# Extra zero-fills of the softmax rescale factors and the overflow SiLU buffer, with re-based counts on two semaphores

A Trainium2 kernel in raw Bass, reviewed for correctness before it was run.

## The reference

~~~python
import numpy as np
import jax
import jax.numpy as jnp
def _softmax(x, axis=-1):
    return jax.nn.softmax(x, axis=axis)
def _gelu(x):
    return jax.nn.gelu(x, approximate=True)
def _silu(x):
    return jax.nn.silu(x)
def _sigmoid(x):
    return jax.nn.sigmoid(x)
def _layernorm(x, axis=-1, eps=1e-05):
    m = jnp.mean(x, axis=axis, keepdims=True)
    v = jnp.var(x, axis=axis, keepdims=True)
    return (x - m) / jnp.sqrt(v + eps)
def _scatter_add(tgt, idx, src, axis=0):
    return tgt.at[idx].add(src)
def _segment_sum(src, seg, n):
    return jax.ops.segment_sum(src, seg, n)
kernel_name = 'mk_perceiver_d1_seqx_r4_5efe26'
def setup_inputs(seed: int=0):
    np.random.seed(seed)
    _w = jnp.asarray
    def _rec_inputs():
        import jax
        import jax.numpy as jnp
        _rk = jax.random.key(seed)
        x = -0.000125 + 0.9999 * jax.random.normal(jax.random.fold_in(_rk, 1), (1, 256, 512), jnp.float32)
        _lenS = 256 - jax.random.randint(jax.random.fold_in(_rk, 7), (1,), 0, max(1, 256 // 4) + 1, jnp.int32)
        _lenS2 = 4096 - jax.random.randint(jax.random.fold_in(_rk, 8), (1,), 0, max(1, 4096 // 4) + 1, jnp.int32)
        _ctx_2048P = jax.random.normal(jax.random.fold_in(_rk, 11), (1, 16, 512), jnp.float32)
        _ctx_2048c = jax.random.dirichlet(jax.random.fold_in(_rk, 511), 0.3 * jnp.ones((16,), jnp.float32), (1, 4096))
        _ctx_2048t = jnp.einsum('bsk,bkd->bsd', _ctx_2048c, _ctx_2048P)
        _ctx_2048t = _ctx_2048t * jax.lax.rsqrt(jnp.mean(jnp.square(_ctx_2048t)) + 1e-12) * 0.953939
        ctx_2048 = -0.000514642 + 1.00011 * (_ctx_2048t + 0.3 * jax.random.normal(jax.random.fold_in(_rk, 611), (1, 4096, 512), jnp.float32))
        _validS = jnp.arange(256)[None, :] < _lenS[:, None]
        _validS2 = jnp.arange(4096)[None, :] < _lenS2[:, None]
        _causal = jnp.tril(jnp.ones((256, 256), dtype=bool))
        mask_BxS2_bk0 = jnp.logical_not(jnp.broadcast_to(_validS2[:, :], (1, 4096)))
        return (x, ctx_2048, mask_BxS2_bk0)
    x, ctx_2048, mask_BxS2_bk0 = _rec_inputs()
    def _L0_xattn_setup():
        import jax, jax.numpy as jnp
        import numpy as np
        key = jax.random.key(seed)
        k1, k2, k3 = jax.random.split(key, 3)
        B, S, D, M = (8, 512, 512, 128)
        hidden_states = jax.random.normal(k1, (B, S, D), dtype=jnp.float32)
        memory_tokens = jax.random.normal(k2, (B, M, D), dtype=jnp.float32)
        memory_mask = jax.random.randint(k3, (B, M), 0, 2).astype(jnp.bool_)
        return {'hidden_states': hidden_states, 'memory_tokens': memory_tokens, 'memory_mask': memory_mask}
    _L0_xattn_all = _L0_xattn_setup()
    _L0_xattn_in = {k: v for k, v in _L0_xattn_all.items() if k in ()}
    del _L0_xattn_all
    def _L0_attn_setup():
        import jax, jax.numpy as jnp
        import numpy as np
        NUM_HEADS = 16
        ROPE_BASE = 10000.0
        QK_GAIN_INIT = 12.0
        EPS = 1e-06
        ROPE_MASK = jnp.asarray(np.tile([1.0, 0.0], NUM_HEADS // 2), dtype=jnp.float32)
        def _rope_cos_sin(seqlen, head_dim, dtype):
            half = head_dim // 2
            inv_freq = ROPE_BASE ** (-jnp.arange(0, half, dtype=jnp.float32) / half)
            theta = jnp.arange(seqlen, dtype=jnp.float32)[:, None] * inv_freq[None, :]
            return (jnp.cos(theta).astype(dtype), jnp.sin(theta).astype(dtype))
        def _apply_rope(t, cos, sin):
            d2 = t.shape[-1] // 2
            t1, t2 = (t[..., :d2], t[..., d2:])
            c = cos[None, :, None, :]
            s = sin[None, :, None, :]
            return jnp.concatenate([t1 * c - t2 * s, t1 * s + t2 * c], axis=-1)
        def _unit_norm(t):
            return t * jax.lax.rsqrt(jnp.sum(t * t, axis=-1, keepdims=True) + EPS)
        key = jax.random.key(seed)
        k0, k1, k2 = jax.random.split(key, 3)
        B, S, Dm = (2, 512, 512)
        x = jax.random.normal(k0, (B, S, Dm), dtype=jnp.float32)
        w_qkv = jax.random.normal(k1, (Dm, 3 * Dm), dtype=jnp.float32) * Dm ** (-0.5)
        w_out = jax.random.normal(k2, (Dm, Dm), dtype=jnp.float32) * Dm ** (-0.5)
        q_gain = jnp.full((NUM_HEADS,), QK_GAIN_INIT, dtype=jnp.float32)
        return {'x': x, 'w_qkv': w_qkv, 'w_out': w_out, 'q_gain': q_gain}
    _L0_attn_all = _L0_attn_setup()
    _L0_attn_in = {k: v for k, v in _L0_attn_all.items() if k in ('w_qkv', 'w_out', 'q_gain')}
    del _L0_attn_all
    def _L0_ffn_setup():
        import jax, jax.numpy as jnp
        import numpy as np
        B, S, H, I, E, K = (2, 256, 512, 192, 64, 8)
        key = jax.random.key(seed)
        ks = jax.random.split(key, 5)
        lecun = lambda k, shape, fan_in: jax.random.normal(k, shape, jnp.float32) / np.sqrt(fan_in).astype(np.float32)
        return {'hidden_states': jax.random.normal(ks[0], (B, S, H), jnp.float32), 'gate_w': lecun(ks[1], (H, E), H), 'gate_proj_w': lecun(ks[2], (E, H, I), H), 'up_proj_w': lecun(ks[3], (E, H, I), H), 'down_proj_w': lecun(ks[4], (E, I, H), I)}
    _L0_ffn_all = _L0_ffn_setup()
    _L0_ffn_in = {k: v for k, v in _L0_ffn_all.items() if k in ('gate_w', 'gate_proj_w', 'up_proj_w', 'down_proj_w')}
    del _L0_ffn_all
    return {'x': x, 'ctx_2048': ctx_2048, 'mask_BxS2_bk0': mask_BxS2_bk0, 'L0_attn_w_qkv': _L0_attn_in['w_qkv'], 'L0_attn_w_out': _L0_attn_in['w_out'], 'L0_attn_q_gain': _L0_attn_in['q_gain'], 'L0_ffn_gate_w': _L0_ffn_in['gate_w'], 'L0_ffn_gate_proj_w': _L0_ffn_in['gate_proj_w'], 'L0_ffn_up_proj_w': _L0_ffn_in['up_proj_w'], 'L0_ffn_down_proj_w': _L0_ffn_in['down_proj_w']}
def reference(x, ctx_2048, mask_BxS2_bk0, L0_attn_w_qkv, L0_attn_w_out, L0_attn_q_gain, L0_ffn_gate_w, L0_ffn_gate_proj_w, L0_ffn_up_proj_w, L0_ffn_down_proj_w):
    import jax
    import jax.numpy as jnp
    def _L0_xattn_ref(hidden_states, memory_tokens, memory_mask):
        import jax, jax.numpy as jnp
        import numpy as np
        B, S, D = hidden_states.shape
        scale = 1.0 / jnp.sqrt(jnp.asarray(D, hidden_states.dtype))
        scores = jnp.einsum('bsd,bmd->bsm', hidden_states, memory_tokens) * scale
        neg_inf = jnp.asarray(-1e+30, scores.dtype)
        scores = jnp.where(memory_mask[:, None, :], scores, neg_inf)
        attn = jax.nn.softmax(scores, axis=-1)
        readout = jnp.einsum('bsm,bmd->bsd', attn, memory_tokens)
        valid_b = jnp.any(memory_mask, axis=-1)
        out = jnp.where(valid_b[:, None, None], readout, jnp.zeros_like(readout))
        return out
    def _L0_attn_ref(x, w_qkv, w_out, q_gain):
        import jax, jax.numpy as jnp
        import numpy as np
        NUM_HEADS = 16
        ROPE_BASE = 10000.0
        QK_GAIN_INIT = 12.0
        EPS = 1e-06
        ROPE_MASK = jnp.asarray(np.tile([1.0, 0.0], NUM_HEADS // 2), dtype=jnp.float32)
        def _rope_cos_sin(seqlen, head_dim, dtype):
            half = head_dim // 2
            inv_freq = ROPE_BASE ** (-jnp.arange(0, half, dtype=jnp.float32) / half)
            theta = jnp.arange(seqlen, dtype=jnp.float32)[:, None] * inv_freq[None, :]
            return (jnp.cos(theta).astype(dtype), jnp.sin(theta).astype(dtype))
        def _apply_rope(t, cos, sin):
            d2 = t.shape[-1] // 2
            t1, t2 = (t[..., :d2], t[..., d2:])
            c = cos[None, :, None, :]
            s = sin[None, :, None, :]
            return jnp.concatenate([t1 * c - t2 * s, t1 * s + t2 * c], axis=-1)
        def _unit_norm(t):
            return t * jax.lax.rsqrt(jnp.sum(t * t, axis=-1, keepdims=True) + EPS)
        B, S, Dm = x.shape
        H = NUM_HEADS
        D = Dm // H
        qkv = (x @ w_qkv).reshape(B, S, 3, H, D)
        q, k, v = (qkv[:, :, 0], qkv[:, :, 1], qkv[:, :, 2])
        q = _unit_norm(q)
        k = _unit_norm(k)
        cos, sin = _rope_cos_sin(S, D, x.dtype)
        m = ROPE_MASK[None, None, :, None]
        q = m * _apply_rope(q, cos, sin) + (1.0 - m) * q
        k = m * _apply_rope(k, cos, sin) + (1.0 - m) * k
        logits = jnp.einsum('bshd,bthd->bhst', q, k) * q_gain[None, :, None, None]
        causal = jnp.tril(jnp.ones((S, S), dtype=bool))
        logits = jnp.where(causal[None, None], logits, jnp.finfo(logits.dtype).min)
        attn = jax.nn.softmax(logits, axis=-1)
        y = jnp.einsum('bhst,bthd->bshd', attn, v).reshape(B, S, Dm)
        return y @ w_out
    def _L0_ffn_ref(hidden_states, gate_w, gate_proj_w, up_proj_w, down_proj_w):
        import jax, jax.numpy as jnp
        import numpy as np
        B, S, H, I, E, K = (2, 256, 512, 192, 64, 8)
        b, s, h = hidden_states.shape
        x = hidden_states.reshape(-1, h)
        router_logits = x @ gate_w
        routing_weights, selected = jax.lax.top_k(router_logits, K)
        routing_weights = jax.nn.softmax(routing_weights, axis=-1)
        flat_sel = selected.reshape(-1)
        order = jnp.argsort(flat_sel)
        hidden_sorted = jnp.repeat(x, K, axis=0)[order]
        group_sizes = jnp.zeros((E,), jnp.int32).at[flat_sel].add(1)
        gate = jax.lax.ragged_dot(hidden_sorted, gate_proj_w, group_sizes)
        up = jax.lax.ragged_dot(hidden_sorted, up_proj_w, group_sizes)
        down = jax.lax.ragged_dot(jax.nn.silu(gate) * up, down_proj_w, group_sizes)
        unsort = jnp.argsort(order)
        out = down[unsort].reshape(-1, K, h)
        out = jnp.sum(out * routing_weights[..., None], axis=1)
        return out.reshape(b, s, h)
    x = x + _L0_xattn_ref(_layernorm(x, axis=-1), ctx_2048, mask_BxS2_bk0)
    x = x + _L0_attn_ref(_layernorm(x, axis=-1), L0_attn_w_qkv, L0_attn_w_out, L0_attn_q_gain)
    x = x + _L0_ffn_ref(_layernorm(x, axis=-1), L0_ffn_gate_w, L0_ffn_gate_proj_w, L0_ffn_up_proj_w, L0_ffn_down_proj_w)
    return x
_drawn_inputs = setup_inputs
def setup_inputs(seed=0):
    import zlib
    import numpy as np
    out = dict(_drawn_inputs(seed))
    spreads = {'L0_attn_q_gain': (12.0, 0.2)}
    factors = {}
    for name, (base, spread) in spreads.items():
        noise = np.random.default_rng([zlib.crc32(name.encode()), seed]).standard_normal(out[name].shape)
        drawn = base * np.exp(spread * noise) if base else spread * noise
        out[name] = jnp.asarray(drawn.astype(out[name].dtype))
    for name, factor in factors.items():
        out[name] = (out[name] * factor).astype(out[name].dtype)
    return out
~~~

## The kernel before

This version passed the check below.

Parts that the change does not touch are left out, as marked.

~~~python
import numpy as np
import concourse.bass as bass
from concourse import mybir
from contextlib import ExitStack
F32 = mybir.dt.float32
BF16 = mybir.dt.bfloat16
F16 = mybir.dt.float16
I32 = mybir.dt.int32
U8 = mybir.dt.uint8
ALU = mybir.AluOpType
ACT = mybir.ActivationFunctionType
AX = mybir.AxisListType
P = 128
TOK, D = 256, 512
TH = TOK // P
DC = D // P
MEM = 4096
GRP = 512
NG = MEM // GRP
KC = GRP // P
HEADS, HD = 16, 32
HG = 4
EXP_N, TOPK, INTER = 64, 8, 192
TAIL = INTER - P
SLOTS = TOK * TOPK
BLK = 64
RING = 8
EPS_LN, EPS_UNIT = 1e-5, 1e-6
XSCALE = float(1.0 / np.sqrt(np.float32(D)))
BIG = 1e30
LOWEST = -3.0e38
def perceiver(nc, x, ctxm, mask, w_qkv, w_out, q_gain, gate_w, gate_proj, up_proj, down_proj,
              rope_cs, out):
    es = ExitStack()
    with es:
        def sb(name, shape, dt=F32):
            return es.enter_context(nc.sbuf_tensor(name, shape, dt))
        def sem(name):
            return es.enter_context(nc.semaphore(name))
        psum = es.enter_context(nc.psum_tensor("psum", [P, 8, 512], F32))
# ... lines 41 to 70 left out
        SLOT_W = 2 * DC * INTER + 2 * D
        ring = sb("ring", [P, RING, SLOT_W])
        XA_W = 13 * 1024
        arena = ring[:, :, :].rearrange("p r n -> p (r n)")[:, RING * SLOT_W - XA_W:]
        RING_FREE = (RING * SLOT_W - XA_W) // SLOT_W
# ... lines 76 to 100 left out
        nbias = sb("nbias", [P, TH])
        alpha = sb("alpha", [P, TH])
        r_sum = sb("r_sum", [P, TH])
        l_run = sb("l_run", [P, TH])
# ... lines 105 to 119 left out
        PAD = SLOTS + BLK
# ... lines 121 to 163 left out
        blocks = sb("blocks", [1, EXP_N], I32)
        silu = sb("silu", [P, 3, 2, BLK])
        hid = sb("hid", [P, 3, 2, BLK])
        s_x = sem("x_loaded")
# ... lines 168 to 192 left out
        s_o = sem("readout_in_psum")
        s_oc = sem("readout_added")
        s_x1 = sem("x1_ready")
        s_out = sem("out_stored")
# ... lines 197 to 252 left out
        s_y = sem("expert_out_in_psum")
        s_yc = sem("expert_out_copied")
        s_ogu = sem("more_gate_up_in_psum")
        s_osi = sem("more_silu_ready")
        s_oh = sem("more_hidden_ready")
        s_oy = sem("more_out_in_psum")
        s_oyc = sem("more_out_copied")
        s_ct = sem("outputs_transposed_in_psum")
        s_cta = sem("outputs_copied_act")
        s_ctd = sem("outputs_copied_dve")
        s_mm = sem("outputs_mixed")
        s_fin = sem("result_ready")
        block = es.enter_context(nc.Block())
        QK_BANKS = (6, 7, 0, 1)
        PT_BANKS = (6, 7, 0)
        def bounded(at):
            return at.with_bounds(min_val=0, max_val=SLOTS)
        class Chain:
            def __init__(self, eng, s, base=0):
                self.eng, self.s, self.base, self.n = eng, s, base, 0
            def step(self, ins, wait=True):
                self.n += 1
                ins.then_inc(self.s, 1)
                if wait:
                    self.wait()
            def wait(self):
                self.eng.wait_ge(self.s, self.base + self.n)
        ctx_rows = ctxm[0].rearrange("(g c p) d -> g p c d", g=NG, p=P)
        @block.sync
        def _(sp):
            sp.dma_start(mask_u8[:, :], mask[0].rearrange("(g n) -> g n", g=NG)).then_inc(s_mask, 16)
            sp.dma_start(x_sb[:, :, :], x[0].rearrange("(h p) d -> p h d", p=P)).then_inc(s_x, 16)
            sp.wait_ge(s_plan, 1)
            n = sp.value_load(plan[0:1, 15:16], min_val=1, max_val=NG)
            g = sp.value_load(plan[0:1, 0:1], min_val=0, max_val=NG - 1)
            sp.dma_start(ctx_k, ctx_rows[g]).then_inc(s_ck, 16)
            with sp.Fori(0, n) as i:
                gv = sp.value_load(plan[0:1, bass.ds(i, 1)], min_val=0, max_val=NG - 1)
                sp.wait_ge(s_oc, 2 * i)
                sp.dma_start(ctx_v[:, bass.ds(i % 2, 1)], ctx_rows[gv]).then_inc(s_cv, 16)
                gk = sp.value_load(plan[0:1, bass.ds(i + 1, 1)], min_val=0, max_val=NG - 1)
                sp.wait_ge(s_t, DC * (i + 1))
                sp.dma_start(ctx_k, ctx_rows[gk]).then_inc(s_ck, 16)
            def load_expert(e, r):
                slot = ring[:, r, :]
                half = DC * INTER
                gu = slot[:, 0:2 * half].rearrange("p (c n) -> p c n", c=DC)
                for dst, src in ((gu[:, :, 0:INTER], gate_proj[e].rearrange("(p c) n -> p c n", c=DC)),
                                 (gu[:, :, INTER:], up_proj[e].rearrange("(p c) n -> p c n", c=DC)),
                                 (slot[0:TAIL, 2 * half:2 * half + D], down_proj[e, TAIL:2 * TAIL, :]),
                                 (slot[TAIL:P, 2 * half:2 * half + D], down_proj[e, 0:TAIL, :]),
                                 (slot[TAIL:P, 2 * half + D:], down_proj[e, P:INTER, :])):
                    sp.dma_start(dst, src).then_inc(s_w[r], 16)
            for r in range(RING):
                if r == RING_FREE:
                    sp.wait_ge(s_x1, 2)
                load_expert(r, r)
            with sp.Fori(1, EXP_N // RING) as lap:
                for r in range(RING):
                    sp.wait_ge(s_y, lap * RING - RING + r + 1)
                    load_expert(lap * RING + r, r)
            for h in range(TH):
                sp.wait_ge(s_fin, h + 1)
                sp.dma_start(out[0, h * P:(h + 1) * P, :], x_sb[:, h]).then_inc(s_out, 16)
            sp.wait_ge(s_out, 32)
        @block.gpsimd
        def _(pool):
            ch = Chain(pool, s_gpc)
            ch.step(pool.memset(ident[:, :], 0.0), wait=False)
            ch.step(pool.memset(ones_b[:, :], 1.0), wait=False)
            ch.step(pool.memset(ident_b[:, :], 0.0), wait=False)
            ch.step(pool.memset(causal_b[:, :, :], 0.0), wait=False)
            ch.step(pool.memset(same_b[:, :, :], 0.0), wait=False)
            ch.step(pool.memset(before_b[:, :, :], 1.0), wait=False)
            ch.step(pool.memset(later_b[:, :, :], 1.0), wait=True)
            pool.affine_select(out=ident[:, :], in_=ident[:, :], compare_op=ALU.not_equal, fill=1.0,
                               base=0, pattern=[[-1, P]], channel_multiplier=1).then_inc(s_const, 1)
# ... lines 330 to 347 left out
            for r in range(RING):
                if r == RING_FREE:
                    pool.wait_ge(s_x1, 2)
                pool.memset(ring[0:TAIL, r, SLOT_W - D:], 0.0).then_inc(s_zero, 1)
            pool.memset(hid[0:TAIL, :, 1], 0.0).then_inc(s_zero, 1)
        def inverse_root(dve, ch, y, v, t):
            yi, vi = y.bitcast(I32), v.bitcast(I32)
            ch.step(dve.tensor_scalar(yi, vi, 1, None, ALU.logical_shift_right))
            ch.step(dve.tensor_scalar(yi, yi, -1.0, float(0x5F3759DF), ALU.mult, ALU.add))
            for _ in range(3):
                ch.step(dve.tensor_tensor(t, y, y, ALU.mult))
                ch.step(dve.scalar_tensor_tensor(t, t, -0.5, v, ALU.mult, ALU.mult))
                ch.step(dve.scalar_tensor_tensor(y, t, 1.5, y, ALU.add, ALU.mult))
        def layer_norm(dve, ch):
            for h in range(TH):
                ch.step(dve.bn_stats(stats[:, h, :], x_sb[:, h, :]), wait=False)
            ch.wait()
            for h in range(TH):
                ch.step(dve.bn_aggr(meanvar[:, h, :], stats[:, h, :]), wait=False)
            ch.wait()
            ch.step(dve.tensor_scalar(var_eps[:, :], meanvar[:, :, 1], EPS_LN, None, ALU.add))
            inverse_root(dve, ch, rstd[:, :], var_eps[:, :], root_t[:, :])
            for h in range(TH):
                dve.tensor_scalar(xn[:, h, :], x_sb[:, h, :], meanvar[:, h, 0:1], rstd[:, h:h + 1],
                                  ALU.subtract, ALU.mult).then_inc(s_xn, 1)
        def transpose_xn(pe, banks):
            for c in range(DC):
                for h in range(TH):
                    last = pe.transpose(banks[c // 2][:, (c % 2) * TOK + h * P:(c % 2) * TOK + (h + 1) * P],
                                        xn[:, h, c::DC], ident[:, :])
                if c % 2:
                    last.then_inc(s_xnt, 1)
        def copy_xnT(dve, done, b):
            for j in range(2):
                dve.wait_ge(s_xnt, done + j + 1)
                dve.tensor_copy(xnT[:, 2 * j:2 * j + 2, :],
                                bank[b + j].rearrange("p (c t) -> p c t", c=2)).then_inc(s_xnT, 1)
        @block.vector
        def _(dve):
            ch = Chain(dve, s_dve)
            for h in range(TH):
                dve.memset(o_acc[:, h], 0.0).then_inc(s_oc, 1)
            ch.step(dve.memset(l_run[:, :], 0.0), wait=False)
            ch.step(dve.memset(m_run[:, :], LOWEST), wait=False)
            dve.wait_ge(s_const, 4)
            ch.step(dve.tensor_copy(col_b[:, :], col_i[0:NG, :]), wait=False)
            dve.wait_ge(s_mask, 16)
            ch.step(dve.tensor_reduce(flag[:, :], mask_u8[:, :], AX.X, ALU.max))
            dve.tensor_copy(flag_b[:, :], flag[:, :]).then_inc(s_flag, 1)
            ch.step(dve.tensor_scalar(bias8[:, :], mask_u8[:, :], 1.0, BIG, ALU.subtract, ALU.mult))
            dve.wait_ge(s_pos, 1)
            ch.step(dve.tensor_scalar(pick[:, :], row8[:, :], bank[7][0:NG, 0:1], flag[:, :],
                                      ALU.is_equal, ALU.mult))
            dve.tensor_copy(pick_b[:, :], pick[:, :]).then_inc(s_pick, 1)
            ch.step(dve.tensor_scalar(any_valid[:, :], bank[7][:, 1:2], 1.0, None, ALU.min), wait=False)
            ch.step(dve.memset(plan[:, :], 0))
            dve.wait_ge(s_list, 1)
            ch.step(dve.tensor_copy(plan[0:1, 0:NG], bank[6][0:1, 0:NG]), wait=False)
            dve.tensor_scalar(plan[0:1, 15:16], bank[7][0:1, 1:2], 1.0, None, ALU.max).then_inc(s_plan, 1)
            dve.wait_ge(s_x, 16)
            layer_norm(dve, ch)
            copy_xnT(dve, 0, 4)
            def copy_ctxT(k):
                for c in (2, 3):
                    dve.wait_ge(s_t, DC * k + c + 1)
                    dve.tensor_copy(ctxT[:, c, :], bank[c][:, :]).then_inc(s_td, 1)
            dve.wait_ge(s_plan, 1)
            n = dve.value_load(plan[0:1, 15:16], min_val=1, max_val=NG)
            copy_ctxT(0)
            STEPS = 10
            with dve.Fori(0, n) as i:
                lc = Chain(dve, s_dvl, base=i * STEPS)
                dve.tensor_scalar(bias_g[:, :], bias8[:, :], pick[:, bass.ds(i, 1)], None, ALU.mult).then_inc(s_bias, 1)
                for h in range(TH):
                    hs = slice(h, h + 1)
                    dve.wait_ge(s_s, 2 * i + h + 1)
                    lc.step(dve.tensor_reduce(m_grp[:, hs], bank[4 + h][:, :], AX.X, ALU.max))
                    lc.step(dve.tensor_tensor(m_new[:, hs], m_run[:, hs], m_grp[:, hs], ALU.max))
                    lc.step(dve.tensor_tensor(m_diff[:, hs], m_run[:, hs], m_new[:, hs], ALU.subtract), wait=False)
                    dve.tensor_scalar(nbias[:, hs], m_new[:, hs], -XSCALE, None, ALU.mult).then_inc(s_nb, 1)
                    lc.wait()
                    lc.step(dve.tensor_copy(m_run[:, hs], m_new[:, hs]), wait=False)
                copy_ctxT(i + 1)
                for h in range(TH):
                    dve.wait_ge(s_pt, 2 * i + h + 1)
                    dve.tensor_copy(probsT[:, h], bank[6 + h][:, :].rearrange("p (k t) -> p k t", k=KC)).then_inc(s_ptc, 1)
                for h in range(TH):
                    hs = slice(h, h + 1)
                    dve.wait_ge(s_al, 2 * i + h + 1)
                    dve.wait_ge(s_p, 2 * i + h + 1)
                    lc.step(dve.scalar_tensor_tensor(l_run[:, hs], l_run[:, hs], alpha[:, hs], r_sum[:, hs],
                                                     ALU.mult, ALU.add), wait=False)
                    dve.wait_ge(s_o, 2 * i + h + 1)
                    dve.scalar_tensor_tensor(o_acc[:, h], o_acc[:, h], alpha[:, hs], bank[4 + h][:, :],
                                             ALU.mult, ALU.add).then_inc(s_oc, 1)
                lc.wait()
                assert lc.n == STEPS, lc.n
            dve.wait_ge(s_oc, 2 * n + 2)
            dve.wait_ge(s_ta, 2 * n + 2)
            ch.step(dve.reciprocal(o_scale[:, :], l_run[:, :]))
            ch.step(dve.tensor_scalar(o_scale[:, :], o_scale[:, :], any_valid[:, :], None, ALU.mult))
            for h in range(TH):
                dve.scalar_tensor_tensor(x_sb[:, h], o_acc[:, h], o_scale[:, h:h + 1], x_sb[:, h],
                                         ALU.mult, ALU.add).then_inc(s_x1, 1)
            dve.wait_ge(s_x1, 2)
            layer_norm(dve, ch)
            copy_xnT(dve, 2, 6)
            dve.wait_ge(s_small, 32)
            for h in range(TH):
                dve.wait_ge(s_sq, 2 * h + 2)
                ch.step(dve.tensor_reduce(head_ss[:, h], squares[:, h].rearrange("p (a d) -> p a d", d=HD), AX.X, ALU.add))
                ch.step(dve.tensor_scalar(head_ss[:, h], head_ss[:, h], EPS_UNIT, None, ALU.add))
                inverse_root(dve, ch, head_r[:, h], head_ss[:, h], head_t[:, h])
                ch.step(dve.tensor_tensor(head_r[:, h, 0:HEADS], head_r[:, h, 0:HEADS], gain_sb[:, :], ALU.mult))
                for j in range(2):
                    ch.step(dve.tensor_tensor(
                        qk_n[:, h, j * D:(j + 1) * D].rearrange("p (a d) -> p a d", d=HD),
                        bank[3 * h + j].rearrange("p (a d) -> p a d", d=HD),
                        head_r[:, h, j * HEADS:(j + 1) * HEADS].unsqueeze(2).to_broadcast([P, HEADS, HD]),
                        ALU.mult), wait=False)
                ch.wait()
                even = qk_n[:, h].rearrange("p (a d) -> p a d", d=2 * HD)
                t1, t2 = even[:, :, 0:HD // 2], even[:, :, HD // 2:HD]
                cos = cs_sb[:, h, 0, :].unsqueeze(1).to_broadcast([P, HEADS, HD // 2])
                sin = cs_sb[:, h, 1, :].unsqueeze(1).to_broadcast([P, HEADS, HD // 2])
                parts = [rot[:, n].rearrange("p (a d) -> p a d", d=HD // 2) for n in range(4)]
                for dst, t, f in zip(parts, (t1, t2, t1, t2), (cos, sin, sin, cos)):
                    ch.step(dve.tensor_tensor(dst, t, f, ALU.mult), wait=False)
                ch.wait()
                ch.step(dve.tensor_tensor(t1, parts[0], parts[1], ALU.subtract), wait=False)
                dve.tensor_tensor(t2, parts[2], parts[3], ALU.add).then_inc(s_rot, 1)
                ch.wait()
            for g in (1, 3):
                dve.wait_ge(s_qkp, g + 1)
                dve.tensor_copy(qkT[:, g, :], bank[QK_BANKS[g]]).then_inc(s_qkd, 1)
            def row_max(g):
# ... lines 484 to 543 left out
            dve.wait_ge(s_first, 1)
            ch.step(dve.tensor_scalar(first1[:, :], bank[2][:, 1:2], 1.0, None, ALU.add))
            ch.step(dve.tensor_tensor(last1[:, :], first1[:, :], bank[2][:, 0:1], ALU.add), wait=False)
            dve.wait_ge(s_cT, 1)
            ch.step(dve.scalar_tensor_tensor(slotT, bank[1][:, 0:TOK], first1[:, :], chosenT, ALU.add, ALU.mult))
            ch.step(dve.tensor_scalar(digits[0:EXP_N], slotT[0:EXP_N], BLK - 1, None, ALU.bitwise_and), wait=False)
            ch.step(dve.tensor_scalar(digits[EXP_N:P], slotT[EXP_N:P], -BLK, None, ALU.bitwise_and))
            dve.tensor_copy(digits_b, digits).then_inc(s_dig, 1)
            for q in range(4):
                cols = slice(q * 512, (q + 1) * 512)
                ch.step(dve.tensor_scalar(owner[:, cols], slot1_row[:, cols], first1[:, :], None, ALU.is_ge))
                dve.scalar_tensor_tensor(owner[:, cols], slot1_row[:, cols], last1[:, :], owner[:, cols],
                                         ALU.is_lt, ALU.mult).then_inc(s_own, 1)
                for h in range(TH):
                    dve.wait_ge(s_sl, TH * q + h + 1)
                    dve.tensor_tensor(pick_t[:, h, cols], bank[4 + 2 * (q % 2) + h], slot1_row[:, cols], ALU.is_equal).then_inc(s_pk, 1)
                if q:
                    continue
                ch.step(dve.tensor_scalar(cnt_i[:, :], bank[2][0:1, EXP_N:2 * EXP_N], float(BLK - 1), None, ALU.add))
                ch.step(dve.tensor_scalar(cnt_i[:, :], cnt_i[:, :], -BLK, None, ALU.bitwise_and))
                ch.step(dve.tensor_scalar(cnt_i[:, :], cnt_i[:, :], float(BLK), float(4096 // BLK), ALU.max, ALU.mult))
                dve.tensor_tensor(blocks[:, :], cnt_i[:, :], bank[2][0:1, 2 * EXP_N:3 * EXP_N], ALU.add).then_inc(s_blk, 1)
            dve.wait_ge(s_rwc, 1)
            ch.step(dve.tensor_copy(rwT_a, rwT))
            ch.step(dve.tensor_tensor(rwT_r, rwT, rwT_a, ALU.subtract))
            ch.step(dve.tensor_copy(rwT_b, rwT_r))
            ch.step(dve.memset(rwT_c, 0.0))
            ch.step(dve.tensor_tensor(rwT_c[0:EXP_N], rwT_r[0:EXP_N], rwT_b[0:EXP_N], ALU.subtract), wait=False)
            ch.step(dve.tensor_copy(rwT_ab[0:EXP_N], rwT_a[0:EXP_N]), wait=False)
            dve.tensor_copy(rwT_ab[EXP_N:P], rwT_b[EXP_N:P]).then_inc(s_rp, 1)
            ch.wait()
            for c in range(SLOTS // P):
                dve.wait_ge(s_mw, c + 1)
                dve.scalar_tensor_tensor(mixT[:, c], bank[4 + c % 4][:, 0:TOK], slot1_col[:, c:c + 1], mix_w[:, c % 2],
                                         ALU.is_equal, ALU.mult).then_inc(s_mix, 1)
            ch.step(dve.memset(xgT[:, :, SLOTS:PAD], 0.0))
            for n in range(2):
                dve.memset(silu[TAIL:P, n], 0.0).then_inc(s_yc, 1)
            for n in range(2):
                dve.memset(hid[TAIL:P, n], 0.0).then_inc(s_h, 1)
            more = dve.alloc_register("dve_more")
            dve.reg_mov(more, 0)
            def hidden(b, gu):
                dve.tensor_tensor(hid[0:TAIL, b, 0], silu[0:TAIL, b, 0], gu[0:TAIL, 2 * BLK:3 * BLK], ALU.mult)
                return dve.tensor_tensor(hid[TAIL:P, b], silu[TAIL:P, b],
                                         gu[TAIL:P, BLK:3 * BLK].rearrange("p (k s) -> p k s", k=2), ALU.mult)
            with dve.Fori(0, EXP_N // RING) as lap:
                for r in range(RING):
                    e = lap * RING + r
                    row = dve.value_load(blocks[0:1, bass.ds(e, 1)], min_val=4096, max_val=4096 * 4 + SLOTS)
                    dve.wait_ge(s_si, e + 1)
                    dve.wait_ge(s_yc, e + 1)
                    hidden(r % 2, bank[r % 2]).then_inc(s_h, 1)
                    nblk = row >> 12
                    with dve.If(nblk > 1):
                        with dve.Fori(1, nblk):
                            v = dve.snap(more)
                            dve.wait_ge(s_osi, v + 1)
                            hidden(2, bank[4]).then_inc(s_oh, 1)
                            dve.reg_add(more, more, 1)
            for c in range(SLOTS // P):
                if c % 2:
                    dve.wait_ge(s_ct, c + 1)
                    dve.tensor_copy(xn[:, 1], bank[7]).then_inc(s_ctd, 1)
            for h in range(TH):
                dve.wait_ge(s_mm, h + 1)
                dve.tensor_tensor(x_sb[:, h], x_sb[:, h], bank[4 + h], ALU.add).then_inc(s_fin, 1)
        @block.scalar
        def _(act):
            act.dma_start(cs_sb[:, :, :, :], rope_cs.rearrange("(h p) a d -> p h a d", p=P)).then_inc(s_small, 16)
            act.dma_start(gain_sb[:, :], q_gain.partition_broadcast(P)).then_inc(s_small, 16)
            act.wait_ge(s_plan, 1)
            n = act.value_load(plan[0:1, 15:16], min_val=1, max_val=NG)
            def copy_ctxT(k):
                for c in (0, 1):
                    act.wait_ge(s_t, DC * k + c + 1)
                    act.activation(ctxT[:, c, :], bank[c][:, :], ACT.Copy).then_inc(s_ta, 1)
# ... lines 621 to 624 left out
            with act.Fori(0, n) as i:
                for h in range(TH):
                    act.wait_ge(s_nb, 2 * i + h + 1)
                    act.activation(probs[:, h], bank[4 + h][:, :], ACT.Exp, bias=nbias[:, h:h + 1], scale=XSCALE,
                                   accum_out=r_sum[:, h:h + 1]).then_inc(s_p, 1)
                    act.activation(alpha[:, h:h + 1], m_diff[:, h:h + 1], ACT.Exp, scale=XSCALE).then_inc(s_al, 1)
                copy_ctxT(i + 1)
            for h in range(TH):
# ... lines 633 to 663 left out
            for h in range(TH):
                act.wait_ge(s_xr1, h + 1)
                act.activation(xparts[:, h, 1], xn[:, h].rearrange("p (q c) -> p c q", c=DC), ACT.Copy).then_inc(s_xp2, 1)
            act.wait_ge(s_tv, 1)
            for h in range(TH):
                act.activation(rexp[:, h], logits[:, h], ACT.Exp, bias=ntop[:, h:h + 1]).then_inc(s_ex, 1)
            act.wait_ge(s_rank, 1)
            act.activation(chosenT, bank[1][:, TOK:2 * TOK], ACT.Copy).then_inc(s_cT, 1)
            act.wait_ge(s_rwt, 1)
            act.activation(rwT, bank[3][:, 0:TOK], ACT.Copy).then_inc(s_rwc, 1)
            for q in range(4):
                for c in range(DC):
                    act.wait_ge(s_xg, DC * q + c + 1)
                    act.activation(xgT[:, c, q * 512:(q + 1) * 512], bank[c], ACT.Copy).then_inc(s_xgc, 1)
            for c in range(SLOTS // P):
                act.wait_ge(s_mx, c + 1)
                if c >= 2:
                    act.wait_ge(s_mix, c - 1)
                act.activation(mix_w[:, c % 2], bank[4 + c % 4][:, TOK:2 * TOK], ACT.Copy).then_inc(s_mw, 1)
            act.wait_ge(s_mix, SLOTS // P)
            more = act.alloc_register("act_more")
            act.reg_mov(more, 0)
            before = act.alloc_register("act_before")
            def silus(b, gu):
                act.activation(silu[TAIL:P, b, 0], gu[0:TAIL, 0:BLK], ACT.Silu)
                act.activation(silu[0:TAIL, b, 0], gu[TAIL:P, 0:BLK], ACT.Silu)
                return act.activation(silu[TAIL:P, b, 1], gu[0:TAIL, BLK:2 * BLK], ACT.Silu)
            def copy_out(b, at):
                return act.activation(yT_s[:, :, bass.ds(at, BLK)], b[:, 0:DC * BLK].rearrange("p (c s) -> p c s", c=DC), ACT.Copy)
            def expert(lap, r):
                e = lap * RING + r
                row = act.value_load(blocks[0:1, bass.ds(e, 1)], min_val=4096, max_val=4096 * 4 + SLOTS)
                act.wait_ge(s_gu, e + 1)
                act.wait_ge(s_h, e + 1)
                silus(r % 2, bank[r % 2]).then_inc(s_si, 1)
                if not (isinstance(lap, int) and r == 0):
                    act.wait_ge(s_y, e)
                    act.wait_ge(s_yc, e + 1)
                    act.wait_ge(s_oyc, act.snap(more))
                    at = bounded(act.snap(before))
                    copy_out(bank[2 + (r + 1) % 2], at).then_inc(s_yc, 1)
                first = bounded(row & 4095)
                act.reg_mov(before, first)
                nblk = row >> 12
                with act.If(nblk > 1):
                    with act.Fori(1, nblk) as j:
                        v = act.snap(more)
                        act.wait_ge(s_ogu, v + 1)
                        silus(2, bank[4]).then_inc(s_osi, 1)
                        act.wait_ge(s_oy, v + 1)
                        act.wait_ge(s_yc, e + 2)
                        act.wait_ge(s_oyc, v)
                        at = bounded(first + j * BLK)
                        copy_out(bank[5], at).then_inc(s_oyc, 1)
                        act.reg_add(more, more, 1)
            act.wait_ge(s_blk, 1)
            for r in range(RING):
                expert(0, r)
            with act.Fori(1, EXP_N // RING) as lap:
                for r in range(RING):
                    expert(lap, r)
            act.wait_ge(s_y, EXP_N)
            act.wait_ge(s_yc, EXP_N + 1)
            act.wait_ge(s_oyc, act.snap(more))
            at = bounded(act.snap(before))
            copy_out(bank[3], at).then_inc(s_yc, 1)
            for c in range(0, SLOTS // P, 2):
                act.wait_ge(s_ct, c + 1)
                act.activation(xn[:, 0], bank[6], ACT.Copy).then_inc(s_cta, 1)
        @block.tensor
        def _(pe):
            pe.wait_ge(s_const, 4)
            pe.wait_ge(s_flag, 1)
            pe.matmul(bank[7][0:NG, 0:1], later_b[0:NG, 0, 0:NG], flag_b[:, :], start=True, stop=True)
            pe.matmul(bank[7][:, 1:2], ones_b[0:NG, :], flag_b[:, :], start=True, stop=True).then_inc(s_pos, 1)
            pe.wait_ge(s_pick, 1)
            pe.matmul(bank[6][0:1, 0:NG], col_b[:, :], pick_b[:, :], start=True, stop=True).then_inc(s_list, 1)
            pe.wait_ge(s_xn, 2)
            transpose_xn(pe, bank[4:6])
            pe.wait_ge(s_plan, 1)
            n = pe.value_load(plan[0:1, 15:16], min_val=1, max_val=NG)
            def transpose_ctx():
                for c in range(DC):
                    for k in range(KC):
                        last = pe.transpose(bank[c][:, k * P:(k + 1) * P], ctx_k[:, k, c::DC], ident[:, :])
                    last.then_inc(s_t, 1)
            pe.wait_ge(s_ck, 16)
            transpose_ctx()
            pe.wait_ge(s_xnT, 2)
            with pe.Fori(0, n) as i:
                pe.wait_ge(s_bias, i + 1)
                pe.wait_ge(s_ta, 2 * i + 2)
                pe.wait_ge(s_td, 2 * i + 2)
                for h in range(TH):
                    pe.wait_ge(s_oc, 2 * i + h + 1)
                    pe.matmul(bank[4 + h][:, :], ones_b[0:NG, :], bias_g[:, :], start=True, stop=False)
                    for c in range(DC):
                        last = pe.matmul(bank[4 + h][:, :], xnT[:, c, h * P:(h + 1) * P], ctxT[:, c, :],
                                         start=False, stop=(c == DC - 1))
                    last.then_inc(s_s, 1)
                pe.wait_ge(s_ck, 16 * (i + 2))
                transpose_ctx()
                for h in range(TH):
                    pe.wait_ge(s_p, 2 * i + h + 1)
                    for k in range(KC):
                        last = pe.transpose(bank[6 + h][:, k * P:(k + 1) * P], probs[:, h, k * P:(k + 1) * P], ident[:, :])
                    last.then_inc(s_pt, 1)
                pe.wait_ge(s_cv, 16 * (i + 1))
                for h in range(TH):
                    pe.wait_ge(s_ptc, 2 * i + h + 1)
                    for k in range(KC):
                        last = pe.matmul(bank[4 + h][:, :], probsT[:, h, k, :], ctx_v[:, bass.ds(i % 2, 1), k, :],
                                         start=(k == 0), stop=(k == KC - 1))
                    last.then_inc(s_o, 1)
            pe.wait_ge(s_tables, 6)
            pe.wait_ge(s_ta, 2 * n + 2)
            pe.wait_ge(s_xn, 4)
            transpose_xn(pe, bank[6:8])
            pe.wait_ge(s_xnT, 4)
            pe.wait_ge(s_wq, 16)
            for h in range(TH):
                for j in range(3):
                    for c in range(DC):
                        last = pe.matmul(bank[3 * h + j], xnT[:, c, h * P:(h + 1) * P], wqkv_sb[:, c, j * D:(j + 1) * D],
                                         start=(c == 0), stop=(c == DC - 1))
                    last.then_inc(s_qkv, 1)
            for h in range(TH):
                pe.wait_ge(s_rot, h + 1)
                for g in range(HG):
                    for j in range(2):
                        last = pe.transpose(bank[QK_BANKS[g]][:, j * TOK + h * P:j * TOK + (h + 1) * P],
                                            qk_n[:, h, j * D + g * P:j * D + (g + 1) * P], ident[:, :])
                    if h:
# ... lines 797 to 911 left out
                pe.matmul(dst[:, TOK:2 * TOK], own, rwT_c, start=False, stop=True).then_inc(s_mx, 1)
            pe.wait_ge(s_blk, 1)
            pe.wait_ge(s_xgc, 4 * DC)
            pe.wait_ge(s_mix, SLOTS // P)
            more = pe.alloc_register("pe_more")
            pe.reg_mov(more, 0)
            def gate_up(r, dst, at):
                w = ring[:, r, 0:2 * DC * INTER].rearrange("p (c n) -> p c n", c=DC)
                for part in range(3):
                    for c in range(DC):
                        last = pe.matmul(dst[:, part * BLK:(part + 1) * BLK], w[:, c, part * P:(part + 1) * P],
                                         xgT[:, c, bass.ds(at, BLK)], start=(c == 0), stop=(c == DC - 1))
                return last
            def down(r, b, dst):
                w = ring[:, r, 2 * DC * INTER:].rearrange("p (k n) -> p k n", k=2)
                for c in range(DC):
                    for k in range(2):
                        last = pe.matmul(dst[:, c * BLK:(c + 1) * BLK], w[:, k, c * P:(c + 1) * P], hid[:, b, k],
                                         start=(k == 0), stop=(k == 1))
                return last
            def expert(lap, r):
                e = lap * RING + r
                row = pe.value_load(blocks[0:1, bass.ds(e, 1)], min_val=4096, max_val=4096 * 4 + SLOTS)
                first = bounded(row & 4095)
                pe.wait_ge(s_w[r], 80 * (lap + 1))
                pe.wait_ge(s_h, e + 1)
                gate_up(r, bank[r % 2], first).then_inc(s_gu, 1)
                if not (isinstance(lap, int) and r == 0):
                    pe.wait_ge(s_h, e + 2)
                    pe.wait_ge(s_yc, e)
                    down((r - 1) % RING, (r + 1) % 2, bank[2 + (r + 1) % 2]).then_inc(s_y, 1)
                nblk = row >> 12
                with pe.If(nblk > 1):
                    with pe.Fori(1, nblk) as j:
                        v = pe.snap(more)
                        at = bounded(first + j * BLK)
                        gate_up(r, bank[4], at).then_inc(s_ogu, 1)
                        pe.wait_ge(s_oh, v + 1)
                        pe.wait_ge(s_oyc, v)
                        down(r, 2, bank[5]).then_inc(s_oy, 1)
                        pe.reg_add(more, more, 1)
            pe.wait_ge(s_zero, RING + 1)
            for r in range(RING):
                expert(0, r)
            with pe.Fori(1, EXP_N // RING) as lap:
                for r in range(RING):
                    expert(lap, r)
            pe.wait_ge(s_h, EXP_N + 2)
            pe.wait_ge(s_yc, EXP_N)
            down(RING - 1, 1, bank[3]).then_inc(s_y, 1)
            pe.wait_ge(s_yc, EXP_N + 2)
            def transpose_out(c):
                if c >= 2:
                    pe.wait_ge((s_cta, s_ctd)[c % 2], c // 2)
                for k in range(DC):
                    last = pe.transpose(bank[6 + c % 2][:, k * P:(k + 1) * P], yT_s[:, k, c * P:(c + 1) * P], ident[:, :])
                last.then_inc(s_ct, 1)
            transpose_out(0)
            for c in range(SLOTS // P):
                if c + 1 < SLOTS // P:
                    transpose_out(c + 1)
                pe.wait_ge((s_cta, s_ctd)[c % 2], c // 2 + 1)
                for h in range(TH):
                    last = pe.matmul(bank[4 + h], mixT[:, c, h * P:(h + 1) * P], xn[:, c % 2],
                                     start=(c == 0), stop=(c == SLOTS // P - 1))
                    if c == SLOTS // P - 1:
                        last.then_inc(s_mm, 1)
_INS = ['x', 'ctx_2048', 'mask_BxS2_bk0', 'L0_attn_w_qkv', 'L0_attn_w_out', 'L0_attn_q_gain', 'L0_ffn_gate_w',
        'L0_ffn_gate_proj_w', 'L0_ffn_up_proj_w', 'L0_ffn_down_proj_w']
def kernel(**inputs):
    import numpy as _np
    import concourse.bacc as _bacc
    from concourse import mybir as _mybir
    from concourse.bass_utils import run_bass_kernel_spmd as _run
    nc = _bacc.Bacc("TRN2", target_bir_lowering=False, num_devices=1)
    arrays, args = {}, []
    for name in _INS:
        a = _np.ascontiguousarray(inputs[name])
        arrays[f"in_{name}_dram"] = a
        args.append(nc.dram_tensor(f"in_{name}_dram", a.shape, _mybir.dt.from_np(a.dtype), kind="ExternalInput").ap())
# ... lines 992 to 994 left out
    args.append(nc.dram_tensor("rope_dram", (TOK, 2, HD // 2), _mybir.dt.float32, kind="ExternalInput").ap())
    args.append(nc.dram_tensor("out_0_dram", (1, TOK, D), _mybir.dt.float32, kind="ExternalOutput").ap())
# ... lines 997 to 1000 left out
~~~

## The change

The change clears `alpha` at the start of the vector program and the upper half of the third `silu` buffer before the expert loop, so both are defined before first use. Each clear signals through an existing semaphore, `s_oc` for `alpha` and `s_oyc` for `silu`. Every wait on those two semaphores is raised by one to keep its meaning.

~~~diff
--- before.py
+++ after.py
@@ -287,9 +287,9 @@
             g = sp.value_load(plan[0:1, 0:1], min_val=0, max_val=NG - 1)
             sp.dma_start(ctx_k, ctx_rows[g]).then_inc(s_ck, 16)
             with sp.Fori(0, n) as i:
                 gv = sp.value_load(plan[0:1, bass.ds(i, 1)], min_val=0, max_val=NG - 1)
-                sp.wait_ge(s_oc, 2 * i)
+                sp.wait_ge(s_oc, 2 * i + 1)
                 sp.dma_start(ctx_v[:, bass.ds(i % 2, 1)], ctx_rows[gv]).then_inc(s_cv, 16)
                 gk = sp.value_load(plan[0:1, bass.ds(i + 1, 1)], min_val=0, max_val=NG - 1)
                 sp.wait_ge(s_t, DC * (i + 1))
                 sp.dma_start(ctx_k, ctx_rows[gk]).then_inc(s_ck, 16)
@@ -386,8 +386,9 @@
         def _(dve):
             ch = Chain(dve, s_dve)
             for h in range(TH):
                 dve.memset(o_acc[:, h], 0.0).then_inc(s_oc, 1)
+            dve.memset(alpha[:, :], 0.0).then_inc(s_oc, 1)
             ch.step(dve.memset(l_run[:, :], 0.0), wait=False)
             ch.step(dve.memset(m_run[:, :], LOWEST), wait=False)
             dve.wait_ge(s_const, 4)
             ch.step(dve.tensor_copy(col_b[:, :], col_i[0:NG, :]), wait=False)
@@ -441,9 +442,9 @@
                     dve.scalar_tensor_tensor(o_acc[:, h], o_acc[:, h], alpha[:, hs], bank[4 + h][:, :],
                                              ALU.mult, ALU.add).then_inc(s_oc, 1)
                 lc.wait()
                 assert lc.n == STEPS, lc.n
-            dve.wait_ge(s_oc, 2 * n + 2)
+            dve.wait_ge(s_oc, 2 * n + 3)
             dve.wait_ge(s_ta, 2 * n + 2)
             ch.step(dve.reciprocal(o_scale[:, :], l_run[:, :]))
             ch.step(dve.tensor_scalar(o_scale[:, :], o_scale[:, :], any_valid[:, :], None, ALU.mult))
             for h in range(TH):
@@ -578,8 +579,9 @@
                                          ALU.is_equal, ALU.mult).then_inc(s_mix, 1)
             ch.step(dve.memset(xgT[:, :, SLOTS:PAD], 0.0))
             for n in range(2):
                 dve.memset(silu[TAIL:P, n], 0.0).then_inc(s_yc, 1)
+            dve.memset(silu[TAIL:P, 2], 0.0).then_inc(s_oyc, 1)
             for n in range(2):
                 dve.memset(hid[TAIL:P, n], 0.0).then_inc(s_h, 1)
             more = dve.alloc_register("dve_more")
             dve.reg_mov(more, 0)
@@ -698,9 +700,9 @@
                 silus(r % 2, bank[r % 2]).then_inc(s_si, 1)
                 if not (isinstance(lap, int) and r == 0):
                     act.wait_ge(s_y, e)
                     act.wait_ge(s_yc, e + 1)
-                    act.wait_ge(s_oyc, act.snap(more))
+                    act.wait_ge(s_oyc, act.snap(more) + 1)
                     at = bounded(act.snap(before))
                     copy_out(bank[2 + (r + 1) % 2], at).then_inc(s_yc, 1)
                 first = bounded(row & 4095)
                 act.reg_mov(before, first)
@@ -711,9 +713,9 @@
                         act.wait_ge(s_ogu, v + 1)
                         silus(2, bank[4]).then_inc(s_osi, 1)
                         act.wait_ge(s_oy, v + 1)
                         act.wait_ge(s_yc, e + 2)
-                        act.wait_ge(s_oyc, v)
+                        act.wait_ge(s_oyc, v + 1)
                         at = bounded(first + j * BLK)
                         copy_out(bank[5], at).then_inc(s_oyc, 1)
                         act.reg_add(more, more, 1)
             act.wait_ge(s_blk, 1)
@@ -723,9 +725,9 @@
                 for r in range(RING):
                     expert(lap, r)
             act.wait_ge(s_y, EXP_N)
             act.wait_ge(s_yc, EXP_N + 1)
-            act.wait_ge(s_oyc, act.snap(more))
+            act.wait_ge(s_oyc, act.snap(more) + 1)
             at = bounded(act.snap(before))
             copy_out(bank[3], at).then_inc(s_yc, 1)
             for c in range(0, SLOTS // P, 2):
                 act.wait_ge(s_ct, c + 1)
@@ -754,9 +756,9 @@
                 pe.wait_ge(s_bias, i + 1)
                 pe.wait_ge(s_ta, 2 * i + 2)
                 pe.wait_ge(s_td, 2 * i + 2)
                 for h in range(TH):
-                    pe.wait_ge(s_oc, 2 * i + h + 1)
+                    pe.wait_ge(s_oc, 2 * i + h + 2)
                     pe.matmul(bank[4 + h][:, :], ones_b[0:NG, :], bias_g[:, :], start=True, stop=False)
                     for c in range(DC):
                         last = pe.matmul(bank[4 + h][:, :], xnT[:, c, h * P:(h + 1) * P], ctxT[:, c, :],
                                          start=False, stop=(c == DC - 1))
@@ -946,9 +948,9 @@
                         v = pe.snap(more)
                         at = bounded(first + j * BLK)
                         gate_up(r, bank[4], at).then_inc(s_ogu, 1)
                         pe.wait_ge(s_oh, v + 1)
-                        pe.wait_ge(s_oyc, v)
+                        pe.wait_ge(s_oyc, v + 1)
                         down(r, 2, bank[5]).then_inc(s_oy, 1)
                         pe.reg_add(more, more, 1)
             pe.wait_ge(s_zero, RING + 1)
             for r in range(RING):
~~~

## The check

The check is the build for the chip, then a run in the instruction-level simulator with its race detector on. The run must end, and the outputs must be finite and agree with the reference within bounds. The ways it can end:

A. it passes
B. a data race: two accesses to the same memory (SBUF, PSUM or DRAM) that nothing orders, a PSUM bank conflict among them
C. a semaphore race: a wait that different increments can meet, or an increment or clear that is not ordered with a wait and can change what the wait sees
D. deadlock or hang: instructions wait on each other for ever, whether the build finds the cycle, the simulator stops, or the run times out
E. NaN or inf turns up in an output or on the way
F. wrong values: finite, but they differ from the reference by more than the check allows
G. a read of memory that was never written or still holds another tile's data, or an access out of bounds
H. the build refuses the kernel: no space, an operand or instruction that the hardware rules do not allow, or a check of the builder such as low-precision accumulation
I. the chip stops the program with an error

## The review, before the run

The change adds one increment to `s_oc` and one to `s_oyc`. The main risk is a wait left on the old base, or an initial increment that can be confused with a later one.

**`s_oc` counts.** DVE alone increments it. There are three increments at the start (two `o_acc` memsets, then `alpha`), then two per trip, so it stands at 3 + 2k after k trips.
- SP reuses `ctx_v[i % 2]` at trip i, so trip i-2 must be finished: 3 + 2(i-1) = 2i+1. The code has `sp.wait_ge(s_oc, 2 * i + 1)`. At i=0 it asks for 1, which is already met because SP has passed `s_plan`.
- PE overwrites `bank[4 + h]` after the accumulate of trip i-1, half h: 3 + 2(i-1) + h + 1 = 2i+h+2. The code matches. At i=0 it asks for 2 and 3, both supplied by memsets.
- The DVE wait after the loop is `2 * n + 3`, the full total. With n=8 that is 19.
- No wait asks for more than the increments that precede it, so no cycle appears.

**`o_acc` read-modify-write on DVE.** It is ordered through PE: PE waits on `s_oc`, then increments `s_s`, which DVE waits on. At i=0, h=0 PE now requires 2, which covers both `o_acc` memsets. Later trips require exactly the previous accumulate of the same half.

**`alpha`.** DVE clears it and ACT writes it after `act.wait_ge(s_nb, 2 * i + h + 1)`. This place deserves the least trust, because the h=0 path through PE requires only `s_oc >= 2`, which does not count the `alpha` memset.
- The order comes instead from DVE finishing in program order. The `nbias` instruction that raises `s_nb` is far behind the memset in the same queue.
- The earlier passing version already relies on that rule. In `hidden`, the first `tensor_tensor` carries no increment and PE reads its result after the second one's `s_h`.
- The later DVE read of `alpha` waits on `s_al`, so it sees ACT's value. With `m_run` at `LOWEST`, the first factor is 0 anyway, so no value changes.

**`s_oyc` counts.** DVE now adds one and ACT adds one per overflow block, so it stands at 1 + v after v blocks.
- All four waits moved: two with `act.snap(more) + 1`, ACT's overflow `v + 1`, and PE's `v + 1` before `down(r, 2, bank[5])`.
- With two producers, a wait could be met by the wrong one. At v=0 ACT waits for 1 before its own first increment, so only DVE can supply it.
- PE and ACT have also passed `s_h >= 1`, raised by a DVE `hid` memset that follows the `silu` memset.
- For PE at v, ACT's increment v+1 needs `s_oy` v+1, which PE raises only after this wait. The count cannot run ahead.
- With no overflow blocks, every wait asks for 1 and gets it. The DVE memset has no dependency on the expert loop, so it cannot stall.

**`silu[TAIL:P, 2]`.** ACT's `silus(2, bank[4])` follows `act.wait_ge(s_h, e + 1)`, hence the memset. DVE's read follows `s_osi`. `silus` writes both k halves of partitions 64..127, so the zeros are fully overwritten. Buffers 0 and 1 already use the same pattern.

**Shapes and build.** `silu[TAIL:P, 2]` starts at partition 64 and is a [64, 2, 64] fp32 slice. `alpha` is [128, 2] fp32. Both are separate allocations outside the ring arena. Register expressions such as `v + 1` were already used in waits on these engines, so `snap(more) + 1` is not a new form.

**Untouched but checked.** Ring reuse through `s_y`, hidden buffers through `s_h`, and output banks through `s_yc` keep their counts. The `s_yc` base of 2 is unchanged, because the new memset signals `s_oyc`. Numerics are identical.

Chances: A 94%, B 2%, C 1.5%, D 1%, E 0.3%, F 0.4%, G 0.3%, H 0.4%, I 0.1%.

Forecast: A

## The result

The version passed the check.

## Which parts matter

Each of these was run through the same check:

- the change without its part at lines 390 to 445 (from `ch.step(dve.memset(l_run[:, :], 0.0), wait=False)`) of the kernel before: deadlocked ("DeadlockException: Deadlock detected! / simulate(): machine quiescent with 34 timeline(s) still parked — deadlock: /   core 0 I-1313: parked on DeviceAcquire { device: Engine { engine: Activation, component: WAIT_STAGE }, role: OTHER, parts: DeviceParts { mask: 65535, mode: 0 } }")
- the change without its part at lines 702 to 715 (from `act.wait_ge(s_oyc, act.snap(more))`) of the kernel before: passed the check
- the change without its part at lines 758 to 950 (from `pe.wait_ge(s_oc, 2 * i + h + 1)`) of the kernel before: passed the check

## Why

The change adds one increment to each of two semaphores and raises the waits on them by one. `s_oc` stands at 3 when the context loop begins and at 3 + 2k after k trips. `s_oyc` stands at 1 + v after v overflow blocks. The whole version passed.

**The `alpha` memset and the raised `s_oc` waits.** Here a run decides. Without the memset and with `2 * n + 2` restored, the kernel deadlocked. SP's raised wait stayed too, but by reading it is PE's that closes the cycle. Only the two `o_acc` memsets remain, so `s_oc` starts at 2.
- In trip 0, PE passes `pe.wait_ge(s_oc, 2 * i + h + 2)` for h=0. For h=1 it stops, asking for 3 before the matmuls that raise `s_s` to 2.
- DVE, in code order, reaches `dve.wait_ge(s_s, 2 * i + h + 1)` for h=1, asking for 2, before its accumulate that would raise `s_oc` to 3.

PE waits for DVE and DVE for PE. The tool message names only an Activation instruction that is parked. By reading, ACT has no second `s_nb` to go on with.

**PE's raised waits.** With both PE waits put back to `2 * i + h + 1` and `v`, the check still passed. A second order explains this, by reading.
- For `bank[4 + h]`, PE first passes `pe.wait_ge(s_bias, i + 1)`. DVE raises `s_bias` at the top of trip i, after the accumulates of trip i-1 in its own queue.
- For `bank[5]`, PE first passes `pe.wait_ge(s_oh, v + 1)`. That increment needs `s_osi` v+1, which ACT issues after `copy_out(bank[5], at)` of block v-1.

These raises keep the waits exact but were not needed for this check.

**ACT's raised waits.** With the two waits inside `expert` put back, the check passed too. In the overflow path, `act.wait_ge(s_oy, v + 1)` already implies the count, since PE raises `s_oy` after its own `v + 1` wait. For the ordinary copy, `act.wait_ge(s_yc, e + 1)` counts the two memsets and the ordinary copies, the latest of which stands in ACT's queue behind the overflow copies of all experts before the one being copied; the overflow copies of that same expert write other columns of `yT_s`.

**`alpha` and `silu[TAIL:P, 2]`.** DVE clears `alpha` long before the `nbias` instruction that raises `s_nb`, and ACT writes `alpha` only after that. The `silu` memset precedes the `hid` memsets in DVE's order, and ACT waits on `s_h` before any `silus`. `silus` writes both k halves of partitions 64 to 127, so no value changes.

**SP's raised wait.** At trip 2 SP asks for 5, so both accumulates of trip 0 are done before `ctx_v[0]` is reloaded. Left at `2 * i`, it would ask for 4, met once the h=0 accumulate finishes, while PE may still read `ctx_v[0]` for h=1. That slip is not run. These inputs would not reach it: the mask is true on at most the last 1024 positions, in groups of 512, so n is 1 or 2.

**Not settled.** No run tests SP's wait alone, the `silu` memset alone, the raised wait after the expert laps, or the final `2 * n + 3` alone. Nothing shown says whether any expert had an overflow block, nor which n the check had. With n=1 the restored `s_oc` wait in PE guards no earlier accumulate, and with no overflow block the restored `s_oyc` waits guard no overflow copy.

## On a chip

Several orders rest on one engine finishing its instructions in program order, such as the `alpha` memset before the later `s_nb` increment; that is a reading of the code, accepted by the simulator. The Trainium skill, page "PSUM — Partial Sum Buffer", calls the ScalarE and VectorE queues strict FIFO, while its page "VectorE: DVE Perf Modes" reports that a same-engine read just after a write can be stale without a semaphore. No chip run is shown.

## The review in hindsight

The forecast was right. The step that decided it was the count "it stands at 3 + 2k after k trips", set against each waiter, together with the finding that the `alpha` order comes from "DVE finishing in program order".

Two small points were left out. The review wrote that the accumulator "is ordered through PE: PE waits on `s_oc`" which holds, but it named no second order. The run with PE's waits put back passed, and `pe.wait_ge(s_bias, i + 1)` just above already orders the previous trip's accumulates, as long as DVE finishes in program order.

It also took n=8 as its example, though the mask code limits n to 2, so it did not say that SP's wait at trip 2 lies outside what this check exercises.

## What to carry to other kernels

When an initial increment is added to a semaphore in use, list every waiter and recount from the new base. Here, keeping PE's raised wait without the memset that feeds it deadlocked. A wait that passes on the old base is not proof that the base was irrelevant: look for the second path that orders the same pair, and check that the test data reaches the trip where the count would matter.
